# First version of a fused pre-norm block (latent-KV attention with RoPE, then a SiLU-gated FFN) with hand-placed semaphores in three phases

A Trainium2 kernel in raw Bass, reviewed for correctness before it was run.

## The reference

~~~python
import numpy as np
import jax
import jax.numpy as jnp
def _softmax(x, axis=-1):
    return jax.nn.softmax(x, axis=axis)
def _gelu(x):
    return jax.nn.gelu(x, approximate=True)
def _silu(x):
    return jax.nn.silu(x)
def _sigmoid(x):
    return jax.nn.sigmoid(x)
def _layernorm(x, axis=-1, eps=1e-05):
    m = jnp.mean(x, axis=axis, keepdims=True)
    v = jnp.var(x, axis=axis, keepdims=True)
    return (x - m) / jnp.sqrt(v + eps)
def _scatter_add(tgt, idx, src, axis=0):
    return tgt.at[idx].add(src)
def _segment_sum(src, seg, n):
    return jax.ops.segment_sum(src, seg, n)
kernel_name = 'mk_seq_preln_d1_jaxref_r4_4aedbe'
def setup_inputs(seed: int=0):
    np.random.seed(seed)
    _w = jnp.asarray
    def _L0_attn_setup():
        import jax, jax.numpy as jnp
        import numpy as np
        N_EMBD = 256
        N_HEAD = 16
        HEAD_DIM = N_EMBD // N_HEAD
        KV_RANK = 64
        Q_RANK = 128
        ROPE_DIM = 32
        B, T = (2, 512)
        EPS = 1e-06
        def _rope_tables(T, dim):
            inv_freq = 1.0 / 10000.0 ** (np.arange(0, dim, 2, dtype=np.float32) / dim)
            t = np.arange(T, dtype=np.float32)
            freqs = np.outer(t, inv_freq)
            emb = np.concatenate([freqs, freqs], -1)
            return (jnp.asarray(np.cos(emb)), jnp.asarray(np.sin(emb)))
        def _apply_rope(x, cos, sin):
            d2 = x.shape[-1] // 2
            x1, x2 = (x[..., :d2], x[..., d2:])
            rot = jnp.concatenate([-x2, x1], axis=-1)
            return x * cos[None, None, :, :] + rot * sin[None, None, :, :]
        key = jax.random.key(seed)
        ks = jax.random.split(key, 10)
        def w(k, fan_in, fan_out):
            return jax.random.normal(k, (fan_in, fan_out), dtype=jnp.float32) * fan_in ** (-0.5)
        return {'x': jax.random.normal(ks[0], (B, T, N_EMBD), dtype=jnp.float32), 'W_kv': w(ks[1], N_EMBD, KV_RANK), 'g_kv': jnp.ones((KV_RANK,), dtype=jnp.float32), 'W_kdec': w(ks[2], KV_RANK, N_HEAD * HEAD_DIM), 'W_vdec': w(ks[3], KV_RANK, N_HEAD * HEAD_DIM), 'W_q': w(ks[4], N_EMBD, Q_RANK), 'W_qdec': w(ks[5], Q_RANK, N_HEAD * HEAD_DIM), 'W_krope': w(ks[6], N_EMBD, N_HEAD * ROPE_DIM), 'W_qrope': w(ks[7], Q_RANK, N_HEAD * ROPE_DIM), 'W_o': w(ks[8], N_HEAD * HEAD_DIM, N_EMBD)}
    _L0_attn_in = _L0_attn_setup()
    def _L0_ffn_setup():
        import jax, jax.numpy as jnp
        import numpy as np
        DIM = 256
        HIDDEN = 768
        SCALE = 1.0 / 127.0
        def _dequant(w_int, dtype):
            return w_int.astype(dtype) * jnp.asarray(SCALE, dtype)
        key = jax.random.key(seed)
        k_x, k_g, k_u, k_d = jax.random.split(key, 4)
        x = jax.random.normal(k_x, (4, 512, DIM), dtype=jnp.float32)
        w_gate = jax.random.randint(k_g, (HIDDEN, DIM), -127, 128, dtype=jnp.int32)
        w_up = jax.random.randint(k_u, (HIDDEN, DIM), -127, 128, dtype=jnp.int32)
        w_down = jax.random.randint(k_d, (DIM, HIDDEN), -127, 128, dtype=jnp.int32)
        return {'x': x, 'w_gate': w_gate, 'w_up': w_up, 'w_down': w_down}
    _L0_ffn_in = _L0_ffn_setup()
    _d = {'L0_attn_x': _L0_attn_in['x'], 'L0_attn_W_kv': _L0_attn_in['W_kv'], 'L0_attn_g_kv': _L0_attn_in['g_kv'], 'L0_attn_W_kdec': _L0_attn_in['W_kdec'], 'L0_attn_W_vdec': _L0_attn_in['W_vdec'], 'L0_attn_W_q': _L0_attn_in['W_q'], 'L0_attn_W_qdec': _L0_attn_in['W_qdec'], 'L0_attn_W_krope': _L0_attn_in['W_krope'], 'L0_attn_W_qrope': _L0_attn_in['W_qrope'], 'L0_attn_W_o': _L0_attn_in['W_o'], 'L0_ffn_w_gate': _L0_ffn_in['w_gate'], 'L0_ffn_w_up': _L0_ffn_in['w_up'], 'L0_ffn_w_down': _L0_ffn_in['w_down']}
    _x0 = _d['L0_attn_x']
    _d['L0_attn_x'] = jax.random.normal(jax.random.fold_in(jax.random.key(seed), 1), (2, 2048, 256), dtype=_x0.dtype)
    del _x0
    return _d
def reference(L0_attn_x, L0_attn_W_kv, L0_attn_g_kv, L0_attn_W_kdec, L0_attn_W_vdec, L0_attn_W_q, L0_attn_W_qdec, L0_attn_W_krope, L0_attn_W_qrope, L0_attn_W_o, L0_ffn_w_gate, L0_ffn_w_up, L0_ffn_w_down):
    def _L0_attn_ref(x, W_kv, g_kv, W_kdec, W_vdec, W_q, W_qdec, W_krope, W_qrope, W_o):
        import jax, jax.numpy as jnp
        import numpy as np
        N_EMBD = 256
        N_HEAD = 16
        HEAD_DIM = N_EMBD // N_HEAD
        KV_RANK = 64
        Q_RANK = 128
        ROPE_DIM = 32
        B, T = (2, 512)
        EPS = 1e-06
        def _rope_tables(T, dim):
            inv_freq = 1.0 / 10000.0 ** (np.arange(0, dim, 2, dtype=np.float32) / dim)
            t = np.arange(T, dtype=np.float32)
            freqs = np.outer(t, inv_freq)
            emb = np.concatenate([freqs, freqs], -1)
            return (jnp.asarray(np.cos(emb)), jnp.asarray(np.sin(emb)))
        def _apply_rope(x, cos, sin):
            d2 = x.shape[-1] // 2
            x1, x2 = (x[..., :d2], x[..., d2:])
            rot = jnp.concatenate([-x2, x1], axis=-1)
            return x * cos[None, None, :, :] + rot * sin[None, None, :, :]
        Bx, Tx, C = x.shape
        kv_c = x @ W_kv
        kv_c = kv_c * jax.lax.rsqrt(jnp.mean(kv_c * kv_c, axis=-1, keepdims=True) + EPS) * g_kv
        q_c = x @ W_q
        def heads(y, d):
            return y.reshape(Bx, Tx, N_HEAD, d).transpose(0, 2, 1, 3)
        k_content = heads(kv_c @ W_kdec, HEAD_DIM)
        v = heads(kv_c @ W_vdec, HEAD_DIM)
        q_content = heads(q_c @ W_qdec, HEAD_DIM)
        k_rope = heads(x @ W_krope, ROPE_DIM)
        q_rope = heads(q_c @ W_qrope, ROPE_DIM)
        cos, sin = _rope_tables(Tx, ROPE_DIM)
        q_rope = _apply_rope(q_rope, cos, sin)
        k_rope = _apply_rope(k_rope, cos, sin)
        q = jnp.concatenate([q_content, q_rope], axis=-1)
        k = jnp.concatenate([k_content, k_rope], axis=-1)
        scale = 1.0 / jnp.sqrt(jnp.float32(q.shape[-1]))
        scores = jnp.einsum('bhqd,bhkd->bhqk', q, k) * scale
        causal = jnp.tril(jnp.ones((Tx, Tx), dtype=bool))
        scores = jnp.where(causal[None, None], scores, jnp.float32(-jnp.inf))
        attn = jax.nn.softmax(scores, axis=-1)
        out = jnp.einsum('bhqk,bhkd->bhqd', attn, v)
        out = out.transpose(0, 2, 1, 3).reshape(Bx, Tx, N_HEAD * HEAD_DIM)
        return out @ W_o
    def _L0_ffn_ref(x, w_gate, w_up, w_down):
        import jax, jax.numpy as jnp
        import numpy as np
        DIM = 256
        HIDDEN = 768
        SCALE = 1.0 / 127.0
        def _dequant(w_int, dtype):
            return w_int.astype(dtype) * jnp.asarray(SCALE, dtype)
        wg = _dequant(w_gate, x.dtype)
        wu = _dequant(w_up, x.dtype)
        wd = _dequant(w_down, x.dtype)
        gate = jnp.einsum('bsd,hd->bsh', x, wg)
        up = jnp.einsum('bsd,hd->bsh', x, wu)
        h = jax.nn.silu(gate) * up
        return jnp.einsum('bsh,dh->bsd', h, wd)
    x = L0_attn_x
    x = x + _L0_attn_ref(_layernorm(x, axis=-1), L0_attn_W_kv, L0_attn_g_kv, L0_attn_W_kdec, L0_attn_W_vdec, L0_attn_W_q, L0_attn_W_qdec, L0_attn_W_krope, L0_attn_W_qrope, L0_attn_W_o)
    x = x + _L0_ffn_ref(_layernorm(x, axis=-1), L0_ffn_w_gate, L0_ffn_w_up, L0_ffn_w_down)
    return x
_drawn_inputs = setup_inputs
def setup_inputs(seed=0):
    import zlib
    import numpy as np
    out = dict(_drawn_inputs(seed))
    spreads = {'L0_attn_g_kv': (1.0, 0.2)}
    factors = {}
    for name, (base, spread) in spreads.items():
        noise = np.random.default_rng([zlib.crc32(name.encode()), seed]).standard_normal(out[name].shape)
        drawn = base * np.exp(spread * noise) if base else spread * noise
        out[name] = jnp.asarray(drawn.astype(out[name].dtype))
    for name, factor in factors.items():
        out[name] = (out[name] * factor).astype(out[name].dtype)
    return out
~~~

## The kernel

A first version; none has passed the check yet.

The kernel runs the whole layer in three phases. Phase 1 does layernorm, the KV and Q projections, RMS norm and RoPE, and spills 64-wide per-head Q and K rows to DRAM. Phase 2 does causal attention on transposed scores: Q and K are split into high and low float32r parts for fast matmuls, the negated row maximum enters through an extra contraction row, and a ones column in V gives the softmax denominator. Phase 3 applies W_o, the residual, the second layernorm and the FFN. A small recorder builds each engine's queue and its waits, so that preparation of the next attention unit overlaps the current one.

~~~python
from contextlib import ExitStack
import concourse.bass as bass
from concourse import mybir
F32 = mybir.dt.float32
F32R = mybir.dt.float32r
BF16 = mybir.dt.bfloat16
I32 = mybir.dt.int32
ALU = mybir.AluOpType
ACT = mybir.ActivationFunctionType
AX = mybir.AxisListType
P = 128
B, T, C = 2, 2048, 256
TPB = T // P
NT = B * TPB
H, HD, RD = 16, 16, 32
QD = HD + RD
SL = 64
G = 4
NG = H // G
QB = 512
NQ = T // QB
HID = 768
SCALE = 1.0 / 127.0
LN_EPS = 1e-5
RMS_EPS = 1e-6
SM = float(QD) ** -0.5
VW = 17
class Engine:
    def __init__(self, sem):
        self.sem = sem
        self.count = 0
        self.seen = {}
        self.todo = []
    def wait(self, *tokens):
        for tok in tokens:
            if tok is None:
                continue
            sem, value = tok
            if self.seen.get(id(sem), 0) < value:
                self.seen[id(sem)] = value
                self.todo.append(lambda e, s=sem, v=value: e.wait_ge(s, v))
    def op(self, fn, *tokens, inc=True):
        self.wait(*tokens)
        if inc:
            self.count += 1
            self.todo.append(lambda e: fn(e).then_inc(self.sem, 1))
        else:
            self.todo.append(fn)
        return (self.sem, self.count)
    def dma(self, out, in_, done, *tokens):
        self.wait(*tokens)
        sem, n = done
        n[0] += 16
        self.todo.append(lambda e: e.dma_start(out, in_).then_inc(sem, 16))
        return (sem, n[0])
    def run(self, e):
        for f in self.todo:
            f(e)
def build(nc, x, W_kv, g_kv, W_kdec, W_vdec, W_q, W_qdec, W_krope, W_qrope, W_o, wgT, wuT, wdT, cosd, sind, identd,
          maskd, qs, ks, out):
    with ExitStack() as ctx:
        def sem(name):
            return ctx.enter_context(nc.semaphore(name))
        def dsem(name):
            return (sem(name), [0])
        pe, act, dve, pool, sp = (Engine(sem("s_" + n)) for n in ("pe", "act", "dve", "pool", "sp"))
        def sb(c, name, shape, dt=F32):
            return c.enter_context(nc.sbuf_tensor(name, shape, dt))
        ps = ctx.enter_context(nc.psum_tensor("ps", [P, 8, 512], F32))
        ident = sb(ctx, "ident", [P, P])
        identb = sb(ctx, "identb", [P, P], BF16)
        maskb = sb(ctx, "maskb", [P, P], BF16)
        negh = sb(ctx, "negh", [P, 1])
        V = sb(ctx, "V", [P, NT, H, VW])
        AO = sb(ctx, "AO", [P, NT, C])
        d_c = dsem("d_c")
        ident_in = sp.dma(ident[:, :], identd, d_c)
        ident_in = sp.dma(maskb[:, :], maskd, d_c)
        identb_ok = act.op(lambda e: e.activation(identb[:, :], ident[:, :], ACT.Copy), ident_in)
        negh_ok = pool.op(lambda e: e.memset(negh[:, :], -0.5))
        vone_ok = pool.op(lambda e: e.memset(V[:, :, :, HD:VW], 1.0))
        def rsqrt(dst, src, ready):
            return pool.op(lambda e: e.tensor_tensor(dst, src, negh[:, :], ALU.pow), ready, negh_ok)
        def phase1():
            c = ExitStack()
            W1 = sb(c, "W1", [P, 2, 192])
            WK = sb(c, "WK", [P, 2, 512])
            WKV = sb(c, "WKV", [64, 512])
            WQD = sb(c, "WQD", [P, 256])
            WQR = sb(c, "WQR", [P, 512])
            gk = sb(c, "gk", [64, 1])
            cos = sb(c, "cos", [P, TPB, RD])
            sin = sb(c, "sin", [P, TPB, RD])
            NB = 3
            xs = sb(c, "xs", [P, 4, C])
            xn = sb(c, "xn", [P, NB, C])
            st = sb(c, "st", [P, NB, 16])
            xT = sb(c, "xT", [P, NB, 2, P])
            kq = sb(c, "kq", [P, NB, 192])
            kqT = sb(c, "kqT", [P, NB, 2, P])
            sq = sb(c, "sq", [P, 64])
            t1 = sb(c, "t1", [P, 2, 2, 512])
            t2 = sb(c, "t2", [P, 2, 2, 512])
            qt = sb(c, "qt", [P, NB, H, SL])
            kt = sb(c, "kt", [P, NB, H, SL])
            dw = dsem("d_w")
            w_in = None
            for dst, src in (
                (W1[:, :, 0:64], W_kv.rearrange("(k p) n -> p k n", p=P)),
                (W1[:, :, 64:192], W_q.rearrange("(k p) n -> p k n", p=P)),
                (WK[:, :, :], W_krope.rearrange("(k p) n -> p k n", p=P)),
                (WKV[:, 0:256], W_kdec), (WKV[:, 256:512], W_vdec),
                (WQD[:, :], W_qdec), (WQR[:, :], W_qrope),
                (gk[:, :], g_kv.rearrange("(p a) -> p a", a=1)),
                (cos[:, :, :], cosd.rearrange("(t p) n -> p t n", p=P)),
                (sin[:, :, :], sind.rearrange("(t p) n -> p t n", p=P)),
            ):
                w_in = sp.dma(dst, src, dw)
            gap_ok = None
            for n in range(NB):
                pool.op(lambda e, n=n: e.memset(qt[:, n, :, QD:SL], 0.0))
                pool.op(lambda e, n=n: e.memset(kt[:, n, :, QD:QD + 1], 1.0))
                gap_ok = pool.op(lambda e, n=n: e.memset(kt[:, n, :, QD + 1:SL], 0.0))
            dx = [dsem(f"d_x{i}") for i in range(4)]
            dq = [dsem(f"d_q{i}") for i in range(NB)]
            free = {}
            def tile(t):
                n = t % NB
                b3 = t % 2
                x_in = sp.dma(xs[:, t % 4, :], x[t * P:(t + 1) * P, :], dx[t % 4], free.get(("xs", t % 4)))
                yield
                s = st[:, n, :]
                a = dve.op(lambda e: e.bn_stats(s[:, 0:6], xs[:, t % 4, :]), x_in, free.get(("st", n)))
                a = dve.op(lambda e: e.bn_aggr(s[:, 6:8], s[:, 0:6]), a)
                a = dve.op(lambda e: e.tensor_scalar(s[:, 8:9], s[:, 7:8], LN_EPS, None, ALU.add), a)
                r = rsqrt(s[:, 9:10], s[:, 8:9], a)
                yield
                xn_ok = dve.op(lambda e: e.tensor_scalar(xn[:, n, :], xs[:, t % 4, :], s[:, 6:7], s[:, 9:10],
                                                         ALU.subtract, ALU.mult), r, free.get(("xn", n)))
                free[("xs", t % 4)] = xn_ok
                for k in range(2):
                    tr = pe.op(lambda e, k=k: e.transpose(ps[:, 0, k * P:(k + 1) * P],
                                                          xn[:, n, k * P:(k + 1) * P], ident[:, :]),
                               xn_ok, ident_in, free.get("b0"), inc=k == 1)
                free[("xn", n)] = tr
                xT_ok = act.op(lambda e: e.activation(xT[:, n, :, :], ps[:, 0, 0:256].rearrange("p (k t) -> p k t", k=2),
                                                      ACT.Copy), tr, free.get(("xT", n)))
                free["b0"] = xT_ok
                yield
                for k in range(2):
                    p1 = pe.op(lambda e, k=k: e.matmul(ps[:, 2, 0:192], xT[:, n, k, :], W1[:, k, :],
                                                       start=k == 0, stop=k == 1),
                               xT_ok, w_in, free.get("b2"), inc=k == 1)
                kr = 3 if b3 else 7
                for k in range(2):
                    pk = pe.op(lambda e, k=k: e.matmul(ps[:, kr, :], xT[:, n, k, :], WK[:, k, :],
                                                       start=k == 0, stop=k == 1),
                               free.get(("b", kr)), inc=k == 1)
                free[("xT", n)] = pk
                a = act.op(lambda e: e.activation(sq[:, :], ps[:, 2, 0:64], ACT.Square, accum_out=s[:, 10:11]),
                           p1, free.get("sq"))
                free["sq"] = a
                kq_ok = act.op(lambda e: e.activation(kq[:, n, :], ps[:, 2, 0:192], ACT.Copy), p1, free.get(("kq", n)))
                free["b2"] = kq_ok
                a = dve.op(lambda e: e.tensor_scalar(s[:, 11:12], s[:, 10:11], 1.0 / 64.0, RMS_EPS,
                                                     ALU.mult, ALU.add), kq_ok)
                r = rsqrt(s[:, 12:13], s[:, 11:12], a)
                yield
                kvn = dve.op(lambda e: e.tensor_scalar(kq[:, n, 0:64], kq[:, n, 0:64], s[:, 12:13], None, ALU.mult),
                             r, kq_ok)
                free[("st", n)] = kvn
                pe.op(lambda e: e.transpose(ps[:, 1, P:2 * P], kq[:, n, 64:192], ident[:, :]), kq_ok, free.get("b1"),
                      inc=False)
                tr = pe.op(lambda e: e.transpose(ps[0:64, 1, 0:P], kq[:, n, 0:64], ident[:, :]), kvn)
                free[("kq", n)] = tr
                qT_ok = act.op(lambda e: e.activation(kqT[:, n, 1, :], ps[:, 1, P:2 * P], ACT.Copy),
                               tr, free.get(("kqT", n)))
                kvT_ok = act.op(lambda e: e.activation(kqT[0:64, n, 0, :], ps[0:64, 1, 0:P], ACT.Copy,
                                                       scale=gk[:, 0:1]), w_in)
                free["b1"] = kvT_ok
                yield
                p_kv = pe.op(lambda e: e.matmul(ps[:, 4, :], kqT[0:64, n, 0, :], WKV[:, :], start=True, stop=True),
                             kvT_ok, free.get("b4"))
                p_qd = pe.op(lambda e: e.matmul(ps[:, 5, 0:256], kqT[:, n, 1, :], WQD[:, :], start=True, stop=True),
                             qT_ok, free.get("b5"))
                p_qr = pe.op(lambda e: e.matmul(ps[:, 6, :], kqT[:, n, 1, :], WQR[:, :], start=True, stop=True),
                             free.get("b6"))
                free[("kqT", n)] = p_qr
                kc = act.op(lambda e: e.activation(kt[:, n, :, RD:QD],
                                                   ps[:, 4, 0:256].rearrange("p (h d) -> p h d", h=H), ACT.Copy),
                            p_kv, free.get(("kqt", n)), gap_ok)
                v_ok = act.op(lambda e: e.activation(V[:, t, :, 0:HD],
                                                     ps[:, 4, 256:512].rearrange("p (h d) -> p h d", h=H), ACT.Copy),
                              vone_ok)
                free["b4"] = v_ok
                qc = act.op(lambda e: e.activation(qt[:, n, :, RD:QD],
                                                   ps[:, 5, 0:256].rearrange("p (h d) -> p h d", h=H), ACT.Copy), p_qd)
                free["b5"] = qc
                done = []
                for j, (bank, ready, dst) in enumerate(((kr, pk, kt), (6, p_qr, qt))):
                    y = ps[:, bank, :].rearrange("p (h d) -> p h d", h=H)
                    u1 = t1[:, b3, j, :].rearrange("p (h d) -> p h d", h=H)
                    u2 = t2[:, b3, j, :].rearrange("p (h d) -> p h d", h=H)
                    cb = cos[:, t % TPB, :].unsqueeze(1).to_broadcast([P, H, RD])
                    sa = sin[:, t % TPB, 0:16].unsqueeze(1).to_broadcast([P, H, 16])
                    sc = sin[:, t % TPB, 16:32].unsqueeze(1).to_broadcast([P, H, 16])
                    dve.op(lambda e, u1=u1, y=y, cb=cb: e.tensor_tensor(u1, y, cb, ALU.mult),
                           ready, w_in, free.get(("t", b3, j)), inc=False)
                    dve.op(lambda e, u2=u2, y=y, sa=sa: e.tensor_tensor(u2[:, :, 0:16], y[:, :, 16:32], sa, ALU.mult),
                           inc=False)
                    a = dve.op(lambda e, u2=u2, y=y, sc=sc: e.tensor_tensor(u2[:, :, 16:32], y[:, :, 0:16], sc,
                                                                            ALU.mult))
                    free[("b", kr) if j == 0 else "b6"] = a
                    a = pool.op(lambda e, dst=dst, u1=u1, u2=u2: e.tensor_tensor(dst[:, n, :, 0:RD], u1, u2, ALU.add),
                                a, free.get(("kqt", n)))
                    free[("t", b3, j)] = a
                    done.append(a)
                yield
                sp.dma(ks[t * P:(t + 1) * P, :], kt[:, n, :, :].rearrange("p h d -> p (h d)"), dq[n], done[0], kc)
                free[("kqt", n)] = sp.dma(qs[t * P:(t + 1) * P, :], qt[:, n, :, :].rearrange("p h d -> p (h d)"),
                                          dq[n], done[1], qc)
                stored[t] = free[("kqt", n)]
            staggered([tile(t) for t in range(NT)])
            return c
        stored = {}
        def staggered(gens):
            live = []
            gens = list(gens)
            while gens or live:
                if gens:
                    live.append(gens.pop(0))
                for g in list(live):
                    if next(g, "end") == "end":
                        live.remove(g)
        def barrier():
            toks = [(e.sem, e.count) for e in (pe, act, dve, pool)]
            for e in (pe, act, dve, pool, sp):
                e.wait(*toks)
        c = phase1()
        c.close()
        barrier()
        for e in (pe, act, dve, pool, sp):
            e.wait(*stored.values())
        def phase2():
            c = ExitStack()
            KT = sb(c, "KT", [P, 2, G, T], F32R)
            QA = sb(c, "QA", [P, 2, G, QB], F32R)
            QL = sb(c, "QL", [P, 2, G, QB], F32R)
            tk = sb(c, "tk", [P, 4, G, 2, SL])
            tq = sb(c, "tq", [P, 4, G, 2, SL])
            Pt = sb(c, "Pt", [P, 4, 2, QB])
            mx = sb(c, "mx", [P, 2, 4, G, 4])
            nm = sb(c, "nm", [P, 2, 4, G])
            nmT = sb(c, "nmT", [G, 2, QB], F32R)
            Os = sb(c, "Os", [P, 2, QB])
            rc = sb(c, "rc", [P, 2, 4, G])
            dk = [dsem(f"d_k{i}") for i in range(2)]
            dm = [dsem(f"d_m{i}") for i in range(2)]
            free = {}
            units = [(b, g, q) for b in range(B) for g in range(NG) for q in range(NQ)]
            for i in range(4):
                free[("P", i)] = pool.op(lambda e, i=i: e.memset(Pt[:, i, :, :], 0.0))
            kready = {}
            mready = {}
            qready = {}
            def aux_free():
                return free.get("aux")
            loaded = {}
            def load(u):
                b, g, q = units[u]
                for w, (dst, src) in enumerate(((tk, ks), (tq, qs))):
                    for r in range(4):
                        r0 = (b * TPB + 4 * q + r) * P
                        view = src[r0:r0 + P, g * G * SL:(g + 1) * G * SL].rearrange("p (h d) -> p h d", h=G)
                        for dup in range(2):
                            loaded[u] = sp.dma(dst[:, r, :, dup, :], view, dk[u % 2], free.get(("t", w)))
            def prep(u):
                b, g, q = units[u]
                s, gs = u % 2, (b * NG + g) % 2
                tin = loaded[u]
                for h in range(G):
                    for w, src in ((0, tk), (1, tq)):
                        bank = 6 + w
                        for r in range(4):
                            tr = pe.op(lambda e, r=r, h=h, src=src, bank=bank: e.transpose(
                                ps[:, bank, r * P:(r + 1) * P],
                                src[:, r, h, :, :].rearrange("p a d -> p (a d)"),
                                ident[:, :]), tin, free.get(("ax", bank)), inc=r == 3)
                        free[("t", w)] = tr
                        if w == 0:
                            dst = KT[:, gs, h, q * QB:(q + 1) * QB]
                            a = act.op(lambda e, dst=dst, bank=bank: e.activation(dst, ps[:, bank, :], ACT.Copy),
                                       tr, free.get(("KT", gs)))
                            lo = KT[64:128, gs, h, q * QB:(q + 1) * QB]
                            a = dve.op(lambda e, lo=lo, bank=bank: e.tensor_tensor(
                                lo, ps[64:128, bank, :], lo.bitcast(F32), ALU.subtract), a)
                            kready[(b, g, q)] = a
                        else:
                            dst = QA[:, s, h, :]
                            a = act.op(lambda e, dst=dst, bank=bank: e.activation(dst, ps[:, bank, :], ACT.Copy),
                                       tr, free.get(("Q", s)))
                            a = dve.op(lambda e, dst=dst, lo=QL[:, s, h, :], bank=bank: e.tensor_tensor(
                                lo, ps[:, bank, :], dst.bitcast(F32), ALU.subtract), a, free.get(("Q", s)))
                            qready[u] = a
                        free[("ax", bank)] = a
                        yield
                if u + 1 < len(units):
                    load(u + 1)
                for r in range(4):
                    for hp in range(2):
                        for ch in range(q + 1):
                            n = QB if ch < q else (r + 1) * P
                            nn = max(n, 256)
                            for hh in range(2):
                                h = 2 * hp + hh
                                mm = pe.op(lambda e, h=h, hh=hh, ch=ch, nn=nn, r=r: e.matmul(
                                    ps[:, 6 + hh, 0:nn], QA[:, s, h, r * P:(r + 1) * P],
                                    KT[:, gs, h, ch * QB:ch * QB + nn], start=True, stop=ch < q),
                                    qready[u], kready[(b, g, q)], free.get(("ax", 6 + hh)), inc=hh == 1 and ch < q)
                            if ch == q:
                                for hh in range(2):
                                    mm = pe.op(lambda e, hh=hh, n=n: e.matmul(
                                        ps[:, 6 + hh, n - P:n], identb[:, :], maskb[:, :], start=False, stop=True),
                                        identb_ok, inc=hh == 1)
                            o = mx[:, s, r, 2 * hp:2 * hp + 2, ch:ch + 1]
                            a = dve.op(lambda e, o=o, n=n: e.tensor_reduce(o, ps[:, 6:8, 0:n], AX.X, ALU.max), mm,
                                       free.get(("nm", s)))
                            free[("ax", 6)] = free[("ax", 7)] = a
                            yield
                a = dve.op(lambda e: e.tensor_reduce(nm[:, s, :, :], mx[:, s, :, :, 0:q + 1], AX.X, ALU.max,
                                                     negate=True), a)
                for r in range(4):
                    tr = pe.op(lambda e, r=r: e.transpose(ps[0:G, 6, r * P:(r + 1) * P], nm[:, s, r, :], ident[:, :]),
                               a, free.get(("ax", 6)), inc=r == 3)
                free[("nm", s)] = tr
                a = act.op(lambda e: e.activation(nmT[:, s, :], ps[0:G, 6, :], ACT.Copy), tr, free.get(("nmT", s)))
                free[("ax", 6)] = a
                mready[u] = sp.dma(QA[48:49, s, :, :].bitcast(F32), nmT[:, s, :].bitcast(F32), dm[s], a)
                free[("nmT", s)] = mready[u]
                yield
            def main(u, slot):
                b, g, q = units[u]
                s, gs = u % 2, (b * NG + g) % 2
                ob = 4 + u % 2
                nk = 4 * q + 4
                pend = []
                def scores(kt, hp):
                    d = max(0, kt - 4 * q)
                    c0 = d * P
                    m0 = min(c0, QB - 256)
                    for hh in range(2):
                        h = 2 * hp + hh
                        for w, qq in ((0, QA), (1, QL)):
                            mm = pe.op(lambda e, h=h, hh=hh, w=w, qq=qq: e.matmul(
                                ps[:, 2 * hp + hh, m0:QB], KT[:, gs, h, kt * P:(kt + 1) * P],
                                qq[:, s, h, m0:QB], start=w == 0, stop=w == 1),
                                mready[u], qready[u], kready[(b, g, q)], free.get(("S", hp)), inc=hh == 1 and w == 1)
                    i = (2 * kt + hp) % 4
                    ex = act.op(lambda e, i=i: e.activation(Pt[:, i, :, c0:QB], ps[:, 2 * hp:2 * hp + 2, c0:QB],
                                                            ACT.Exp, scale=SM), mm, free.get(("P", i)))
                    free[("S", hp)] = ex
                    if kt >= 4 * q:
                        ex = pool.op(lambda e, i=i: e.affine_select(
                            out=Pt[:, i, :, c0:c0 + P], in_=Pt[:, i, :, c0:c0 + P], compare_op=ALU.is_ge, fill=0.0,
                            base=0, pattern=[[0, 2], [1, P]], channel_multiplier=-1), ex)
                    return ex
                def values(kt, ready):
                    c0 = max(0, kt - 4 * q) * P
                    t = b * TPB + kt
                    for hp in range(2):
                        i = (2 * kt + hp) % 4
                        for hh in range(2):
                            j = 2 * hp + hh
                            mm = pe.op(lambda e, i=i, hh=hh, j=j: e.matmul(
                                ps[32 * j:32 * j + VW, ob, c0:QB], V[:, t, g * G + j, :], Pt[:, i, hh, c0:QB],
                                start=kt == 0, stop=kt == nk - 1, tile_position=(0, 32 * j)),
                                ready[0], ready[1], free.get(("O", ob)), inc=hh == 1)
                        free[("P", i)] = mm
                    return mm
                for kt in range(nk + 1):
                    ready = []
                    for hp in range(2):
                        if kt < nk:
                            ready.append(scores(kt, hp))
                        slot()
                    if kt > 0:
                        last = values(kt - 1, pend)
                    pend = ready
                free[("Q", s)] = last
                if q == NQ - 1:
                    free[("KT", gs)] = last
                o_ok = dve.op(lambda e: e.tensor_copy(Os[:, u % 2, :], ps[:, ob, :]), last, free.get(("Os", u % 2)))
                free[("O", ob)] = o_ok
                return o_ok
            def finish(u, o_ok):
                b, g, q = units[u]
                for r in range(4):
                    tr = pe.op(lambda e, r=r: e.transpose(ps[:, 6, r * P:(r + 1) * P],
                                                          Os[:, u % 2, r * P:(r + 1) * P], ident[:, :]),
                               o_ok, free.get(("ax", 6)), inc=r == 3)
                free[("Os", u % 2)] = tr
                y = ps[:, 6, :].rearrange("p (r h d) -> p r h d", r=4, h=G)
                a = dve.op(lambda e: e.reciprocal(rc[:, u % 2, :, :], y[:, :, :, HD]), tr)
                t0 = b * TPB + 4 * q
                for r in range(4):
                    a2 = dve.op(lambda e, r=r: e.tensor_tensor(
                        AO[:, t0 + r, g * G * HD:(g + 1) * G * HD].rearrange("p (h d) -> p h d", h=G),
                        y[:, r, :, 0:HD], rc[:, u % 2, r, :].unsqueeze(2).to_broadcast([P, G, HD]), ALU.mult), a)
                free[("ax", 6)] = a2
            load(0)
            for _ in prep(0):
                pass
            for u in range(len(units)):
                bg = prep(u + 1) if u + 1 < len(units) else iter(())
                q1 = units[u + 1][2] if u + 1 < len(units) else 0
                total = 10 + 8 * (q1 + 1)
                slots = 2 * (4 * units[u][2] + 5)
                st = {"s": 0, "d": 0}
                def slot():
                    st["s"] += 1
                    while st["d"] * slots < st["s"] * total:
                        next(bg, None)
                        st["d"] += 1
                o_ok = main(u, slot)
                for _ in bg:
                    pass
                finish(u, o_ok)
            return c
        c = phase2()
        c.close()
        barrier()
        def phase3():
            c = ExitStack()
            WO = sb(c, "WO", [P, 2, C])
            wi = sb(c, "wi", [P, 2, HID], I32)
            wi2 = sb(c, "wi2", [P, 6, C], I32)
            WG = sb(c, "WG", [P, 2, HID])
            WU = sb(c, "WU", [P, 2, HID])
            WD = sb(c, "WD", [P, 6, C])
            xr = sb(c, "xr", [P, 8, C])
            x2 = sb(c, "x2", [P, 12, C])
            st = sb(c, "st3", [P, 4, 16])
            y = sb(c, "y", [P, 4, C])
            aT = sb(c, "aT", [P, 2, 2, P])
            yT = sb(c, "yT", [P, 2, 2, QB])
            sg = sb(c, "sg", [P, 3, QB])
            hT = sb(c, "hT", [P, 2, 6, QB])
            ot = sb(c, "ot", [P, 4, C])
            d1, d2, d3, d4 = dsem("d_w1"), dsem("d_w2"), dsem("d_w3"), dsem("d_w4")
            wo_in = sp.dma(WO[:, :, :], W_o.rearrange("(k p) n -> p k n", p=P), d1)
            a = sp.dma(wi[:, :, :], wgT.rearrange("(k p) n -> p k n", p=P), d2)
            a = dve.op(lambda e: e.tensor_copy(WG[:, :, :], wi[:, :, :]), a)
            b_ = sp.dma(wi2[:, :, :], wdT.rearrange("(k p) n -> p k n", p=P), d3)
            a = sp.dma(wi[:, :, :], wuT.rearrange("(k p) n -> p k n", p=P), d4, a)
            dve.op(lambda e: e.tensor_copy(WU[:, :, :], wi[:, :, :]), a)
            w_ok = dve.op(lambda e: e.tensor_copy(WD[:, :, :], wi2[:, :, :]), b_)
            dx = [dsem(f"d_y{i}") for i in range(8)]
            do = [dsem(f"d_o{i}") for i in range(4)]
            free = {}
            outs = []
            def attn_out(t):
                n = t % 4
                i8, i12, i2 = t % 8, t % 12, t % 2
                x_in = sp.dma(xr[:, i8, :], x[t * P:(t + 1) * P, :], dx[i8], free.get(("xr", i8)))
                for k in range(2):
                    tr = pe.op(lambda e, k=k: e.transpose(ps[:, 0, k * P:(k + 1) * P], AO[:, t, k * P:(k + 1) * P],
                                                          ident[:, :]), free.get("b0"), inc=k == 1)
                a = act.op(lambda e: e.activation(aT[:, i2, :, :], ps[:, 0, 0:256].rearrange("p (k t) -> p k t", k=2),
                                                  ACT.Copy), tr, free.get(("aT", i2)))
                free["b0"] = a
                for k in range(2):
                    mm = pe.op(lambda e, k=k: e.matmul(ps[:, 1, 0:C], aT[:, i2, k, :], WO[:, k, :], start=k == 0,
                                                       stop=k == 1), a, wo_in, free.get("b1"), inc=k == 1)
                free[("aT", i2)] = mm
                a = dve.op(lambda e: e.tensor_tensor(x2[:, i12, :], ps[:, 1, 0:C], xr[:, i8, :], ALU.add),
                           mm, x_in, free.get(("x2", i12)))
                free["b1"] = free[("xr", i8)] = a
                s = st[:, n, :]
                a = dve.op(lambda e: e.bn_stats(s[:, 0:6], x2[:, i12, :]), a, free.get(("st", n)))
                a = dve.op(lambda e: e.bn_aggr(s[:, 6:8], s[:, 0:6]), a)
                a = dve.op(lambda e: e.tensor_scalar(s[:, 8:9], s[:, 7:8], LN_EPS, None, ALU.add), a)
                r = rsqrt(s[:, 9:10], s[:, 8:9], a)
                y_ok = dve.op(lambda e: e.tensor_scalar(y[:, n, :], x2[:, i12, :], s[:, 6:7], s[:, 9:10],
                                                        ALU.subtract, ALU.mult), r, free.get(("y", n)))
                free[("st", n)] = y_ok
                for k in range(2):
                    tr = pe.op(lambda e, k=k: e.transpose(ps[:, 7, k * P:(k + 1) * P], y[:, n, k * P:(k + 1) * P],
                                                          ident[:, :]), y_ok, free.get("b7"), inc=k == 1)
                free[("y", n)] = tr
                blk = t // 4 % 2
                a = act.op(lambda e: e.activation(yT[:, blk, :, n * P:(n + 1) * P],
                                                  ps[:, 7, 0:256].rearrange("p (k t) -> p k t", k=2), ACT.Copy),
                           tr, free.get(("yT", blk)))
                free["b7"] = a
                yready[t] = a
            yready = {}
            def ffn(blk):
                bb = blk % 2
                for m in range(6):
                    for w, W in ((0, WG), (1, WU)):
                        bank = 2 + w + 2 * (m % 2)
                        for k in range(2):
                            mm = pe.op(lambda e, k=k, W=W, bank=bank, m=m: e.matmul(
                                ps[:, bank, :], W[:, k, m * P:(m + 1) * P], yT[:, bb, k, :], start=k == 0,
                                stop=k == 1), yready[4 * blk + 3], w_ok, free.get(("b", bank)), inc=k == 1)
                        if w == 0:
                            sg_ok = act.op(lambda e, bank=bank, m=m: e.activation(sg[:, m % 3, :], ps[:, bank, :],
                                                                                  ACT.Silu, scale=SCALE),
                                           mm, free.get(("sg", m % 3)))
                            free[("b", bank)] = sg_ok
                        else:
                            h_ok = dve.op(lambda e, bank=bank, m=m: e.scalar_tensor_tensor(
                                out=hT[:, bb, m, :], in0=ps[:, bank, :], scalar=SCALE, in1=sg[:, m % 3, :],
                                op0=ALU.mult, op1=ALU.mult), mm, sg_ok, free.get(("hT", bb)))
                            free[("b", bank)] = free[("sg", m % 3)] = h_ok
                    yield
                free[("yT", bb)] = mm
                for r in range(4):
                    t = 4 * blk + r
                    for m in range(6):
                        mm = pe.op(lambda e, m=m, r=r: e.matmul(ps[:, 6, 0:C], hT[:, bb, m, r * P:(r + 1) * P],
                                                                WD[:, m, :], start=m == 0, stop=m == 5),
                                   h_ok, free.get("b6"), inc=m == 5)
                    free[("hT", bb)] = mm
                    o = dve.op(lambda e, r=r, t=t: e.scalar_tensor_tensor(
                        out=ot[:, r, :], in0=ps[:, 6, 0:C], scalar=SCALE, in1=x2[:, t % 12, :], op0=ALU.mult,
                        op1=ALU.add), mm, free.get(("ot", r)))
                    free["b6"] = free[("x2", t % 12)] = o
                    free[("ot", r)] = sp.dma(out[t * P:(t + 1) * P, :], ot[:, r, :], do[r], o)
                    outs.append(free[("ot", r)])
                    yield
            for t in range(4):
                attn_out(t)
            for blk in range(NT // 4):
                for i, _ in enumerate(ffn(blk)):
                    if blk + 1 < NT // 4 and i < 8 and i % 2 == 0:
                        attn_out(4 * blk + 4 + i // 2)
            sp.wait(*outs)
            return c
        c = phase3()
        c.close()
        block = ctx.enter_context(nc.Block())
        for name, eng in (("tensor", pe), ("scalar", act), ("vector", dve), ("gpsimd", pool), ("sync", sp)):
            getter = {"tensor": block.tensor, "scalar": block.scalar, "vector": block.vector,
                      "gpsimd": block.gpsimd, "sync": block.sync}[name]
            @getter
            def _(e, eng=eng):
                eng.run(e)
def kernel(**inputs):
    import numpy as np
    import concourse.bacc as bacc
    from concourse.bass_utils import run_bass_kernel_spmd
    a = {k: np.ascontiguousarray(v) for k, v in inputs.items()}
    inv_freq = 1.0 / 10000.0 ** (np.arange(0, RD, 2, dtype=np.float32) / RD)
    freqs = np.outer(np.arange(T, dtype=np.float32), inv_freq)
    emb = np.concatenate([freqs, freqs], -1)
    cos = np.cos(emb).astype(np.float32)
    sin = np.sin(emb).astype(np.float32)
    sin = np.concatenate([-sin[:, 0:RD // 2], sin[:, RD // 2:RD]], -1)
    i = np.arange(P)
    mask = np.where(i[None, :] > i[:, None], np.float32(-1e30), np.float32(0.0)).astype(mybir.dt.np(BF16))
    arrays = {
        "x": a["L0_attn_x"].reshape(B * T, C),
        "W_kv": a["L0_attn_W_kv"], "g_kv": a["L0_attn_g_kv"], "W_kdec": a["L0_attn_W_kdec"],
        "W_vdec": a["L0_attn_W_vdec"], "W_q": a["L0_attn_W_q"], "W_qdec": a["L0_attn_W_qdec"],
        "W_krope": a["L0_attn_W_krope"], "W_qrope": a["L0_attn_W_qrope"], "W_o": a["L0_attn_W_o"],
        "wgT": np.ascontiguousarray(a["L0_ffn_w_gate"].T), "wuT": np.ascontiguousarray(a["L0_ffn_w_up"].T),
        "wdT": np.ascontiguousarray(a["L0_ffn_w_down"].T),
        "cosd": cos, "sind": np.ascontiguousarray(sin), "identd": np.eye(P, dtype=np.float32), "maskd": mask,
    }
    nc = bacc.Bacc("TRN2", target_bir_lowering=False, num_devices=1)
    feeds, args = {}, []
    for name, arr in arrays.items():
        feeds[name + "_dram"] = arr
        args.append(nc.dram_tensor(name + "_dram", arr.shape, mybir.dt.from_np(arr.dtype), kind="ExternalInput").ap())
    qs = nc.dram_tensor("q_scratch", (B * T, H * SL), F32, kind="Internal").ap()
    ks = nc.dram_tensor("k_scratch", (B * T, H * SL), F32, kind="Internal").ap()
    o = nc.dram_tensor("out_dram", (B * T, C), F32, kind="ExternalOutput").ap()
    build(nc, *args, qs, ks, o)
    r = run_bass_kernel_spmd(nc, [feeds], core_ids=[0])
    return r.results[0]["out_dram"].reshape(B, T, C)
~~~

## The check

The check is the build for the chip, then a run in the instruction-level simulator with its race detector on. The run must end, and the outputs must be finite and agree with the reference within bounds. The ways it can end:

A. it passes
B. a data race: two accesses to the same memory (SBUF, PSUM or DRAM) that nothing orders, a PSUM bank conflict among them
C. a semaphore race: a wait that different increments can meet, or an increment or clear that is not ordered with a wait and can change what the wait sees
D. deadlock or hang: instructions wait on each other for ever, whether the build finds the cycle, the simulator stops, or the run times out
E. NaN or inf turns up in an output or on the way
F. wrong values: finite, but they differ from the reference by more than the check allows
G. a read of memory that was never written or still holds another tile's data, or an access out of bounds
H. the build refuses the kernel: no space, an operand or instruction that the hardware rules do not allow, or a check of the builder such as low-precision accumulation
I. the chip stops the program with an error

## The review, before the run

**Deadlock and counts.** Every wait names a token recorded earlier in the trace, and each engine replays its queue in trace order, so no cycle can form. DMA semaphores are awaited at full totals: `d_c` 32, `d_w` 160, `dk` 256 per unit, `dq` 32 per tile. The next batch on `dq[n]` or `dk[i]` is issued only after consumers of the previous batch have finished. Safe.

**Phase 1 reuse.** With three buffers and older tiles advanced first, each `free` entry exists before tile t+3 needs it. The tightest is `st`: `kvn` of tile t and `bn_stats` of tile t+3 fall in the same round, older first. Banks 0, 1, 2, 4, 5, 6 and the 3/7 pair each wait on their last reader. Same-engine chains (`bn_stats`, `bn_aggr`, add) wait on their own tokens. Safe.

**Phase borders.** `barrier()` waits on all four compute counts, and `stored.values()` covers the spills before phase 2 reads `ks` and `qs`. Safe.

**Phase 2 ordering.** `KT`, `QA`, `QL`, `Pt`, `Os`, `nmT` and the auxiliary banks all have a release token. The row-48 DMA follows the maximum matmuls through `nm`, the transpose and `nmT`. ACT and DVE reads of bank 6 or 7 are serialised. Safe.

**Space.** Phase 2 needs about 140,032 bytes plus 68,640 persistent, about 204 KiB per partition against about 208 usable. It fits.

**Numerics.** The high/low split, sign-folded sine, triangular mask, `SM` scale and dequantisation factors agree with the reference. A maximum taken from the high part of Q is only a shift and cancels in the division.

**Builder risks.** The row-48 copy has output `[1, 4, 512]` and input `[4, 512]`. It also writes a float32r operand through a float32 view. Column-tiled fp32 matmuls with M=17 are unusual. None is clearly illegal.

**Phase 3.** `x2` has twelve slots, `yT` and `hT` two each, and the `wi` reload waits on its conversion. Safe.

**Least trusted: the attention output banks.** `values` writes only `ps[32 * j:32 * j + VW, ob, c0:QB]`, which is 17 of each 32 partitions. Partitions 17–31, 49–63, 81–95 and 113–127 receive nothing in phase 2. The Trainium skill's page "PSUM — Partial Sum Buffer" says that a matmul leaves the data of a quadrant's inactive partitions untouched.

The drain nevertheless reads all 128 partitions: `e.tensor_copy(Os[:, u % 2, :], ps[:, ob, :])`.

- For even units `ob` is 4. Phase 1 filled that bank with `ps[:, 4, :]`, so the gaps hold stale but finite values.
- For odd units `ob` is 5. Phase 1 wrote only `ps[:, 5, 0:256]`. Columns 256–511 of the 60 gap partitions have never been written when unit 1 drains. No memset touches PSUM.

The simulator fills unwritten memory with NaN, so `Os[:, 1, 256:512]` takes NaN in those 60 partitions. `finish` then transposes each block through `ident`. The Trainium skill's page "TensorE: Matmul & The Clock Gate" gives a transpose as `in.T @ identity`. Computed that way, NaN times 0 spreads along the contraction, and every column of token blocks r=2 and r=3 becomes NaN. `reciprocal`, `AO` and the output follow.

If transpose only moves values, the NaN stays in columns 17–31 of each 32, which `y[:, :, :, HD]` and `y[:, r, :, 0:HD]` skip. A check at the copy would still see it. Nothing in the code closes this suspicion. Zeroing bank 5 before phase 2, or draining only the four 17-partition strips into a zeroed `Os`, would.

The remaining doubt is how the fault is reported: as a non-finite value, or as a read of unwritten memory.

Chances: A 14%, B 5%, C 2%, D 1%, E 40%, F 4%, G 22%, H 11%, I 1%.

Forecast: E.

## The result

The version read memory that it had not written, or went out of bounds.

~~~text
RuntimeError: Attempt to read data for psum tensor ps (id: 1) accessed memory that's partially uninitialized
~~~

## The repair

A later version passed the same check. Against the failing version:

~~~diff
--- before.py
+++ after.py
@@ -260,6 +260,8 @@
             units = [(b, g, q) for b in range(B) for g in range(NG) for q in range(NQ)]
             for i in range(4):
                 free[("P", i)] = pool.op(lambda e, i=i: e.memset(Pt[:, i, :, :], 0.0))
+            for ob in (4, 5):
+                free[("O", ob)] = dve.op(lambda e, ob=ob: e.memset(ps[:, ob, :], 0.0))
             kready = {}
             mready = {}
             qready = {}
~~~

## Why

**The fault.** In phase 2 the attention output of a unit is accumulated in bank `ob = 4 + u % 2`. The only writer there is the matmul in `values`, with output `ps[32 * j:32 * j + VW, ob, c0:QB]`. `VW` is 17 and `j` runs from 0 to 3, so 4 × 17 = 68 partitions are written. The other 4 × 15 = 60 partitions (17–31, 49–63, 81–95, 113–127) receive nothing in phase 2.

The drain reads the whole bank: `e.tensor_copy(Os[:, u % 2, :], ps[:, ob, :])`, which covers 128 partitions × 512 columns. What lies in the gaps therefore depends on phase 1.

- **Bank 4.** In phase 1 `p_kv` writes `ps[:, 4, :]` with 128 output partitions and 512 columns. The gaps are stale but written.
- **Bank 5.** In phase 1 `p_qd` writes only `ps[:, 5, 0:256]`. Columns 256–511 of the 60 gap partitions have had no writer when the first unit on this bank is drained.

Unit 0 uses bank 4 and unit 1 uses bank 5. Unit 1 is (b=0, g=0, q=1). Its `kt=0` pass has `c0 = 0`, so all 512 columns of the 68 partitions are written. Its drain then asks for 60 × 256 = 15,360 fp32 words that nothing wrote, beside words that were written. That fits "partially uninitialized" and "psum tensor ps". The semaphore on `last` orders the copy after the matmuls, but it cannot supply data that no instruction produces.

The other PSUM reads in the program take only what was written before them. The maximum reads `0:n` after a matmul over `nn >= n`. The exponential reads `c0:QB` after a matmul over `m0:QB` with `m0 <= c0`. The copy into `nmT` reads only the `G` partitions that the transposes filled.

**The repair.** The whole diff is one loop, `for ob in (4, 5):` with `e.memset(ps[:, ob, :], 0.0)` on the vector engine. Its token goes into `free[("O", ob)]`, and `values` already waits on `free.get(("O", ob))` before it writes. The first matmul into each bank therefore follows the memset. The phase border before it, `barrier()`, orders the memset after the last phase 1 reads of the banks.

Matmuls in every unit write only the same 17-partition strips of these banks. The Trainium skill's page "PSUM — Partial Sum Buffer" states that a matmul leaves the data of a quadrant's inactive partitions alone, so the zeros hold for all of phase 2. The memset does not disturb the sums: each group begins with `start=kt == 0`, which overwrites.

This is a cure and not only a silencing. Every word the drain copies now has a defined value. The transposes in `finish` then take zeros into columns 17–31 of each 32, and `y[:, :, :, HD]` and `y[:, r, :, 0:HD]` never read those columns. By the code, bank 5 is the one that the message needs. Zeroing bank 4 replaces stale phase 1 values with zeros.

**Not settled.** The message names the tensor but not the instruction, bank or unit. That bank 5 in unit 1 is the first offender comes from the code. The passing run zeroed both banks, so it does not separate them. Zeroing bank 5 alone is not run.

## On a chip

Probably little harm, though not never: the Trainium skill's page "PSUM — Partial Sum Buffer" says PSUM data persists from earlier kernels in the same process and reads 0.0 for the first kernel of a fresh one, so the copy would pick up zeros or leftovers in partitions that become, after the transpose, columns the code never uses. If a leftover were NaN or inf, the transpose described as `in.T @ identity` on the page "TensorE: Matmul & The Clock Gate" could spread it into used columns. This rests on those pages and the code; nothing was run on a chip.

## The review in hindsight

The review found the exact cause: 17 of each 32 partitions written, all 128 read, and `ps[:, 5, 0:256]` leaving columns 256–511 of the gaps without a writer in unit 1. Its first suggested cure, zeroing bank 5 before phase 2, is in substance what the repair does.

It then chose E over G. The step that went wrong is "so `Os[:, 1, 256:512]` takes NaN in those 60 partitions": the copy was refused as a read of unwritten memory. The review noted that a check at the copy would see the fault, but it gave more weight to a report of a non-finite value than to a refusal of the copy as a read of unwritten memory.

The question was how the program fails first. By the review's own trace the earliest event is a `tensor_copy` reading words that no instruction had written, before any `transpose` or `reciprocal` that takes those words. That is the plain description of case G, and it needs no argument about whether a transpose multiplies or moves values. The review saw the split ("a non-finite value, or as a read of unwritten memory") but put 40% on the later consequence and 22% on the earlier event.

## What to carry to other kernels

When matmuls fill only strips of a PSUM bank, such as 17 of each 32 partitions with column tiling, compare the written rectangle with the one the evacuating copy reads, in partitions as well as columns. A bank used by an earlier phase may hide the gap: check how much of it that phase wrote, for each bank of a rotating pair. One cure is to zero the bank before the first matmul, ordered after the earlier phase's last accesses and ahead of that matmul, as the passing version does; check that later matmuls keep to the same strips, since the zeros stay only where nothing else writes. When a trace shows a read of words that nothing wrote, consider first a report at that read, as happened here, before one of a later NaN.
